# A change to a kernel

A Trainium2 kernel in raw Bass. Each change is traced through the code before it is run; then its result is given, and at the end why.

## The inputs

From the reference program:

~~~python
kernel_name = 'mk_gnn_preln_d4_gnn_r8_87c4cf'
~~~

The reference program's inputs, by name, type and shape:

~~~text
x: float32 [6250, 128]
src: int32 [206250]
dst: int32 [206250]
edge_attr_128: float32 [206250, 128]
edge_attr_2: float32 [206250, 2]
edge_weight: float32 [206250]
L1_gnn_mW1: float32 [258, 128]
L1_gnn_mb1: float32 [128]
L1_gnn_mW2: float32 [128, 128]
L1_gnn_mb2: float32 [128]
L1_gnn_uW1: float32 [256, 128]
L1_gnn_ub1: float32 [128]
L1_gnn_uW2: float32 [128, 128]
L1_gnn_ub2: float32 [128]
L1_gnn_gamma: float32 [128]
L1_gnn_beta: float32 [128]
L2_gnn_weight: float32 [128, 128]
L2_gnn_bias: float32 [128]
L3_gnn_W1: float32 [3, 128, 128]
L3_gnn_b1: float32 [3, 128]
L3_gnn_g1: float32 [3, 128]
L3_gnn_be1: float32 [3, 128]
L3_gnn_W2: float32 [3, 128, 128]
L3_gnn_b2: float32 [3, 128]
L3_gnn_g2: float32 [3, 128]
L3_gnn_be2: float32 [3, 128]
~~~

## The kernel

This version passes the check below. Parts that the changes do not touch are left out, as marked.

~~~python
from contextlib import ExitStack
import concourse.bass as bass
from concourse import mybir
FP32 = mybir.dt.float32
I32 = mybir.dt.int32
ALU = mybir.AluOpType
ACT = mybir.ActivationFunctionType
ENG = mybir.EngineType
NODES = 6250
EDGES = 206250
F = 128
P = 128
BLOCKS = -(-NODES // P)
# ... lines 14 to 16 left out
SG = -(-(TILES + BLOCKS - 1) // P)
TROWS = SG * P
STEPS = TROWS
U = 16
QUAD = 4
# ... lines 22 to 25 left out
PARTS = 3
KA = 2 * PARTS * PARTS
STAGED = 1 + 4 * BODIES
EPS = 1e-5
FAR = 1 << 20
LAYERS = 3
CHUNK = 4
# ... lines 33 to 49 stand in the diff
RUN = HALF + 1
SUP = 2 * P
SUPS = TROWS * P // SUP
WCH = 5
WGC = WG // WCH
SPECIAL = TROWS
assert WCH * WGC == WG and BODIES * U == STEPS and CHUNKS * CHUNK + 1 == BLOCKS and CHUNKS % 2 == 0 and TROWS >= TILES
def build_gnn(nc, x, rec, dst_rows, ends, sup_ends, attr128, attr2, mW1, mb1, mW2, mb2, uW1, ub1, uW2, ub2, gamma, beta,
              W2g, bias2g, L3W1T, L3b1, L3g1, L3be1, L3W2T, L3b2, L3g2, L3be2, out):
    ctx = ExitStack()
    with ctx:
        def sb(name, shape, dt=FP32):
            return ctx.enter_context(nc.sbuf_tensor(name, shape, dt))
        def sem(name):
            return ctx.enter_context(nc.semaphore(name))
        flag_tab = nc.dram_tensor("flag_tab", (1, 1), I32).ap()
        weight_mat = nc.dram_tensor("weight_mat", (BLOCKS, P, NP), FP32).ap()
        count_mat = nc.dram_tensor("count_mat", (BLOCKS, P, NP), BF16).ap()
        step_tab = nc.dram_tensor("step_tab", (2, AHEAD + TROWS), I32).ap()
        body_tab = nc.dram_tensor("body_tab", (2, BODIES + 1, 32), I32).ap()
# ... lines 70 to 73 left out
        X = sb("X", [P, BLOCKS, F])
        H = sb("H", [P, BLOCKS, F])
        ACC = sb("ACC", [P, BLOCKS, 2 * F + 1])
        T1 = sb("T1", [P, BLOCKS, F])
        BIG = sb("BIG", [P, 2 * NP])
        HT = BIG[:, 0:NP]
        T2 = BIG[:, NP:2 * NP]
        def of_big(at, n):
            return BIG[:, at:at + n], at + n
        G_, at = of_big(0, U * F)
        HE_, at = of_big(at, U * (2 * F + 1))
        DT_, at = of_big(at, 2 * QUAD * P)
        D_, at = of_big(at, U * P)
        RELB_, at = of_big(at, U * P // 2)
        A18_, at = of_big(at, U * P // 2)
        assert at <= 2 * NP
        G = G_.rearrange("p (s f) -> p s f", f=F)
        HE = HE_.rearrange("p (s f) -> p s f", f=2 * F + 1)
        DT = DT_.rearrange("p (s f) -> p s f", f=QUAD * P)
        D = [D_[:, k * P:(k + 1) * P] for k in range(U)]
# ... lines 94 to 97 left out
        REL = REL_WT[:, 0:TROWS]
        WT = REL_WT[:, TROWS:2 * TROWS]
        IDX = sb("IDX", [P, QUADS, QUAD], I32)
        T1f = T1[:, :, :].rearrange("p b f -> p (b f)")
        ACCf = ACC[:, :, :].rearrange("p b f -> p (b f)")
        LO = T1f[:, 0:WINDOWS // 2].bitcast(BF16)
        CODE = T1f[:, WINDOWS // 2:WINDOWS].bitcast(BF16)
        WW = BIG[:, 2 * NP - WINDOWS:2 * NP]
        TD = ACCf[:, 0:WG * SUP]
        RB = ACCf[:, 0:WG * WN * RUN * 3].rearrange("p (g j c r) -> p g j c r", j=WN, c=RUN, r=3)
        TJ = BIG[:, 0:WGC * SUPS].rearrange("p (k c) -> p k c", c=SUPS)
        DLBI = BIG[:, WGC * SUPS:(WGC + 1) * SUPS].bitcast(I32)
        DLB = BIG[:, (WGC + 1) * SUPS:(WGC + 2) * SUPS]
        LOF = BIG[:, 0:WG * P].rearrange("p (g j c) -> p g j c", j=WN, c=HALF)
        CODEF = BIG[:, WG * P:2 * WG * P].rearrange("p (g j c) -> p g j c", j=WN, c=HALF)
        WF = T1f[:, NP - WG * P:NP].rearrange("p (g j c) -> p g j c", j=WN, c=HALF)
# ... lines 114 to 125 stand in the diff
        AT = T1f[:, NP - SG * 2 * P:NP]
        ATv = AT.rearrange("p (g e c) -> p g e c", e=P, c=2)
        PT = BIG[:, 2 * NP - SG * PARTS * P:2 * NP].bitcast(BF16).rearrange("p (g k e) -> p g k e", k=2 * PARTS, e=P)
        WB = [ACCf[:, k * NP:(k + 1) * NP] for k in range(2)]
        CB = [HT.bitcast(BF16)[:, k * NP:(k + 1) * NP] for k in range(2)]
        WIN = [BIG[:, k * NP:(k + 1) * NP] for k in range(2)]
        HP = BIG[:, 0:3 * NP // 2].bitcast(BF16).rearrange("p (b k f) -> p b k f", k=3, f=F)
        CIN = [BIG[:, 3 * NP // 2:2 * NP].bitcast(BF16), REL_WT[:, 0:NP // 2].bitcast(BF16)]
# ... lines 134 to 136 left out
        iotai = T1[:, 1, :].bitcast(I32)
# ... lines 138 to 142 left out
        wpart = [sb(f"wpart{k}", [P, F], BF16) for k in range(PARTS)]
        wmask = sb("wmask", [P, PARTS + 1])
# ... lines 145 to 158 left out
        w2i = sb("w2i", [P, WG], I32)
        wnode = sb("wnode", [P, WN, WG])
        tw = sb("tw", [P, WG])
        twi = sb("twi", [P, WG], I32)
        wstart = sb("wstart", [P, WN, WG], I32)
        held = sb("held", [P, WN, WG])
        over = sb("over", [P, WG])
        flag = sb("flag", [1, 1], I32)
        WS = sb("WS", [P, 2, WPB])
        iotab = sb("iotab", [P, P], BF16)
        iotab1 = sb("iotab1", [P, P], BF16)
        thr = sb("thr", [P, BLOCKS - 1])
        thrb = sb("thrb", [P, BLOCKS - 1])
        dlasti = sb("dlasti", [P, SG], I32)
        dlast = sb("dlast", [P, SG])
        svec = sb("svec", [P, SG])
        sveci = sb("sveci", [P, SG], I32)
# ... lines 176 to 179 left out
        tsi = sb("tsi", [P, SG], I32)
        bsi = sb("bsi", [P, SG], I32)
        esi = sb("esi", [P, SG], I32)
        es2i = sb("es2i", [P, SG], I32)
        ST = sb("ST", [P, BLOCKS, 6])
        MV = sb("MV", [P, BLOCKS, 2])
        rstd = sb("rstd", [P, BLOCKS])
        nmr = sb("nmr", [P, BLOCKS])
        rcnt = sb("rcnt", [P, BLOCKS])
        cn = sb("cn", [P, BLOCKS])
        RS = BIG[:, 2 * NP - SG * 3 * P:2 * NP].rearrange("p (g c r) -> p g c r", c=P, r=3)
# ... lines 191 to 197 stand in the diff
        dlast_in = sem("dlast_in")
        cmp_ready, tau_ready, steps_ready = sem("cmp_ready"), sem("tau_ready"), sem("steps_ready")
        step_rows_out, regs_in = sem("step_rows_out"), sem("step_regs_in")
        rows_gathered, rel_ready = sem("step_rows_gathered"), sem("rel_rows_ready")
        turned, turn_copied = sem("step_rows_turned"), sem("step_table_copied")
        table_out = sem("gather_table_stored")
# ... lines 204 to 234 left out
        hot_ready, hot_plain = sem("window_onehots_ready"), sem("window_plain_onehots_ready")
        part_staged = sem("block_weight_part_staged")
        group_ps, group_out, count_out = sem("group_in_psum"), sem("group_weights_copied"), sem("group_counts_copied")
# ... lines 238 to 240 left out
        wsum_ps, wsum_used, csum_ps, osum_ready = sem("dense_sum_ready"), sem("dense_sum_used"), sem("count_sum_ready"), sem("out_sum_ready")
# ... lines 242 to 260 left out
        def pipeline(eng, lag, values, position):
            got = values(0, U)
            for q in range(QUADS):
                position(0, q, got, lambda part, q=q: q >= part)
            with eng.Fori(1, BODIES) as i:
                got = values(i, U)
                for q in range(QUADS):
                    position(i, q, got, lambda part: True)
            if lag:
                got = values(BODIES, lag * QUAD)
                for q in range(lag):
                    position(BODIES, q, got, lambda part, q=q: q < part)
        def wait_alone(eng, signal, value):
            eng.wait_ge(signal, value)
            eng.sem_inc(waits_passed, 1)
# ... lines 276 to 279 left out
        def registers(engine, row, i, top, lag=0, n=U):
            _, values = nc.values_load_multi_w_load_instructions(
                row[bass.ds(i, 1), AHEAD - lag:AHEAD - lag + n], engines=[engine], min_val=0, max_val=top,
                skip_runtime_bounds_check_because="computed on the chip, at most the last block or tile")
# ... lines 284 to 288 left out
        def bank(pair, par, nb):
            return PS[pair + par][:, 0:nb * P]
        def bank3(pair, par, nb):
            return bank(pair, par, nb).rearrange("p (b f) -> p b f", f=F)
# ... lines 293 to 297 left out
        def staggered(eng, stages):
# ... lines 299 to 301 left out
                    if 0 <= b - lag < BLOCKS:
                        body(b - lag, (b - lag) % 2, (b - lag) // 2)
            for b in range(2 * head):
                apart(b)
            with eng.Fori(head, BLOCKS // 2) as i:
                for u in range(2):
                    for lag, body in stages:
# ... lines 309 to 314 stand in the diff
            eng.wait_ge(flag_out, 16)
            return nc.values_load(flag_tab[0:1, 0:1], engines=[engine], min_val=0, max_val=P * WG)
        def two_ways(eng, overfull, dense, general):
            with eng.If(overfull == 0):
                dense()
            with eng.Else():
                general()
# ... lines 322 to 324 left out
        block = ctx.enter_context(nc.Block())
        @block.sync
        def _(sp):
            sp.dma_start(DLBI, sup_ends.broadcast_to([P, SUPS])).then_inc(dlb_in, 16)
            sp.dma_start(dlasti[:, :], ends).then_inc(dlast_in, 16)
            sp.dma_start(X[:, 0:BLOCKS - 1, :], x[0:(BLOCKS - 1) * P, :].rearrange("(b p) f -> p b f", p=P)).then_inc(x_in, 16)
            sp.wait_ge(acc_ready, 1)
            sp.dma_start(X[0:LAST, BLOCKS - 1, :], x[(BLOCKS - 1) * P:NODES, :]).then_inc(x_in, 16)
            for to, of in ((mW1s[:, 0:F], mW1[0:F, :]), (mW1s[:, F:2 * F], mW1[F:2 * F, :]),
                           *((wc[j * 6 + c * 3:j * 6 + c * 3 + 3, :], mW1[2 * F + c:2 * F + c + 1, :].broadcast_to([3, F])) for j in range(PARTS) for c in range(2)),
# ... lines 335 to 339 left out
                if to.tensor is wc:
                    sp.wait_ge(a18_clear, 1)
                sp.dma_start(to, of).then_inc(weights_in, 16)
# ... lines 343 to 348 left out
            for k in range(2):
                sp.dma_start(body_tab[k, 0:BODIES, 0:AHEAD], step_tab[k, 0:STEPS].rearrange("(i u) -> i u", u=U)[:, 0:AHEAD]).then_inc(regs_in, 16)
                sp.dma_start(body_tab[k, 0:BODIES, AHEAD:AHEAD + U], step_tab[k, AHEAD:AHEAD + STEPS].rearrange("(i u) -> i u", u=U)).then_inc(regs_in, 16)
                sp.dma_start(body_tab[k, BODIES:BODIES + 1, 0:AHEAD], step_tab[k:k + 1, STEPS:STEPS + AHEAD]).then_inc(regs_in, 16)
            sp.wait_ge(relh_ready, 1)
            sp.dma_start(rel_tab[0, :].rearrange("(g p c) -> p g c", p=P, c=P), RELH).then_inc(rel_out, 16)
            sp.wait_ge(flag_ready, 1)
# ... lines 356 to 362 stand in the diff
                block_pairs(sp, store_block)
                sp.wait_ge(mat_out[0], 32 * 25)
                sp.wait_ge(mat_out[1], 32 * 24)
            def load_weights(base):
                def body(b, par, i):
                    sp.wait_ge(wsum_ps, base * BLOCKS + b + 1)
                    sp.dma_start(WIN[par], weight_mat[b, :, :]).then_inc(wblk_in[par], 16)
                block_pairs(sp, body)
            def load_counts(l):
                sp.wait_ge(wsum_used, 2 * BLOCKS + 2)
# ... lines 373 to 386 left out
            two_ways(sp, overfull, store_blocks, lambda: general_table(H, h_ready, C1))
# ... lines 388 to 399 left out
            with sp.Fori(0, LAYERS) as l:
                wait_alone(sp, layer_used, l)
                wait_alone(sp, gelu_done, l * BLOCKS)
                for to, of in ((lw1[:, :], L3W1T[bass.ds(l * F, F), :]), (lw2[:, :], L3W2T[bass.ds(l * F, F), :]),
# ... lines 404 to 407 left out
                    sp.dma_start(to, of).then_inc(layer_in, 16)
                sp.wait_ge(slots_free, STEPS + U)
                sp.wait_ge(h_ready, 4 * C1)
                two_ways(sp, overfull, lambda: load_counts(l), lambda: general_table(H, gelu_done, l * BLOCKS))
            sp.wait_ge(out_ready, 1)
            node_store(sp, out, X, out_stored)
            sp.wait_ge(out_stored, 32)
        @block.gpsimd
        def _(pool):
# ... lines 417 to 425 left out
            pool.iota(w2i[:, :], pattern=[[WN * P, WG]], base=0, channel_multiplier=WN).then_inc(consts, 1)
            def chunk_of(j):
                return range(j * WGC, (j + 1) * WGC)
            for j in range(WCH):
                pool.wait_ge(tw_ready, j + 1)
                for g in chunk_of(j):
                    pool.indirect_dma_start(TD[:, g * SUP:(g + 1) * SUP].bitcast(I32), None, dst_rows, bass.IndirectOffsetOnAxis(ap=twi[:, g:g + 1], axis=0)
                                            ).then_inc(chunk_in[j], 16)
            pool.wait_ge(steps_ready, 1)
            for g in range(SG):
                pool.indirect_dma_start(RS[:, g, :, :].rearrange("p c r -> p (c r)").bitcast(I32), None, rec.rearrange("t c r -> t (c r)"),
# ... lines 437 to 441 left out
            for j in range(WN):
                for k in range(WCH):
                    pool.wait_ge(wstart_ready, j * WCH + k + 1)
                    for g in chunk_of(k):
                        pool.indirect_dma_start(RB[:, g, j, :, :].rearrange("p c r -> p (c r)").bitcast(I32), None, rec.rearrange("t c r -> (t c) r"),
                                                bass.IndirectOffsetOnAxis(ap=wstart[:, j, g:g + 1], axis=0)).then_inc(chunk_in[k], 16)
            pool.sem_inc(slots_free, U)
            pool.sem_inc(general_slots, SLOTS)
            pool.wait_ge(wcopied, WCOPIES)
            def staged_block(b, par, i):
                at = bass.ds(b * WPB, WPB)
# ... lines 453 to 455 left out
                pool.tensor_copy(WST[:, par, 0, :, :], over4(LO[:, at]))
                pool.tensor_copy(WST[:, par, 1, :, :], over4(CODE[:, at]))
                pool.tensor_copy(WST[:, par, 2, :, :], over4(WW[:, at])).then_inc(part_staged, 1)
                wait_alone(pool, part_staged, b * 5 + 1)
                pool.tensor_tensor(WS[:, 0, :], WW[:, at], first(2), ALU.subtract).then_inc(part_staged, 1)
# ... lines 461 to 467 left out
                pool.sem_inc(ws_ready, 1)
# ... lines 469 to 475 left out
            def gathers(table, at, staged, slots, done):
                stage(0, 0, staged)
                with pool.Fori(0, BODIES) as i:
                    for q in range(QUADS):
                        stage(i * U + (q + 1) * QUAD, (q + 1) % QUADS, staged)
                        pool.wait_ge(staged, at * STAGED + (i * 4 + q + 1))
                        wait_alone(pool, slots, at * STEPS + (i * U + (q + 1) * QUAD))
# ... lines 483 to 486 left out
                wait_alone(pool, staged, (at + 1) * STAGED)
            def general(at):
                wait_alone(pool, general_out, (at + 1) * 32)
                gathers(tables[0], at, general_staged, general_slots, general_gathered)
            nothing = lambda: pool.sem_inc(waits_passed, 1)
# ... lines 492 to 501 left out
            pool.sem_inc(idx_free, 1)
# ... lines 503 to 508 left out
        def _(act):
            for s in copied:
                if s not in (q_sb, agg_sb, o_sb, sup_sb):
                    act.sem_inc(s, 1)
# ... lines 513 to 515 left out
            def relu_norm(n):
                act.wait_ge(norm_ready, n)
                def body(c, nb, par):
                    for j in range(nb):
                        b = c * CHUNK + j
                        last = act.activation(H[:, b, :], X[:, b, :], ACT.Relu, bias=nmr[:, bass.ds(b, 1)], scale=rstd[:, bass.ds(b, 1)])
                    last.then_inc(h_ready, 1)
                chunks(act, body)
            def copy_out(ready, done, to, pair, func=ACT.Copy, base=0, as_blocks=False, **kw):
                def body(c, nb, par):
                    act.wait_ge(ready, base + c + 1)
                    if as_blocks:
                        act.activation(blk(to, c, nb), bank3(pair, par, nb), func, **kw).then_inc(done, 1)
                    else:
                        act.activation(cols(to, c, nb), bank(pair, par, nb), func, **kw).then_inc(done, 1)
# ... lines 531 to 534 left out
            for k in range(3 * SG):
                act.wait_ge(turned, k + 1)
                act.activation((SRC, REL, WT)[k % 3][:, k // 3 * P:(k // 3 + 1) * P], PS[k % 4][:, 0:P], ACT.Copy).then_inc(turn_copied, 1)
            act.activation(RELH, RELF, ACT.Copy).then_inc(relh_ready, 1)
            act.wait_ge(at_gathered, 16 * SG)
            for k in range(PARTS - 1):
                if k:
                    act.wait_ge(at_rest, 2 * k)
                for c in range(2):
                    act.activation(PT[:, :, c * PARTS + k, :], ATv[:, :, :, c], ACT.Copy).then_inc(at_high, 1)
            act.wait_ge(at_rest, 2 * (PARTS - 1))
            for j in range(PARTS):
                act.dma_start(at_tab[:, j * 2 * PARTS:(j + 1) * 2 * PARTS, :].rearrange("(g p) k e -> p g (k e)", p=P),
                              PT.rearrange("p g k e -> p g (k e)")).then_inc(at_out, 16)
            act.wait_ge(at_out, 16 * PARTS)
            act.wait_ge(step_rows_out, 48)
            for k in range(WCOPIES):
# ... lines 552 to 569 stand in the diff
                act.wait_ge(mat_out[1], 32 * 24)
            act.wait_ge(rel_out, 16)
            overfull = flag_of(ENG.Activation, act)
            two_ways(act, overfull, copied_blocks, lambda: act.sem_inc(waits_passed, 1))
            stds(2)
            relu_norm(2)
            copy_out(hT_ps, hT_sb, HT, 0)
            copy_out(p_ps, p_sb, T2n, 2, as_blocks=True)
            act.wait_ge(table_out, 32)
            def stage(col, q):
                act.activation(IDX[:, q, :], SRC[:, bass.ds(col, QUAD)], ACT.Copy).then_inc(staged, 1)
# ... lines 581 to 597 left out
            act.wait_ge(at_out, 16 * PARTS)
# ... lines 599 to 615 left out
            def parts(l):
                def first(c, nb, par):
                    act.activation(HP[:, bass.ds(c * CHUNK, nb), 0, :], blk(H, c, nb), ACT.Copy).then_inc(part1, 1)
                def second(c, nb, par):
                    act.wait_ge(part2, l * C1 + c + 1)
                    act.activation(HP[:, bass.ds(c * CHUNK, nb), 1, :], ACC[:, bass.ds(c * CHUNK, nb), 0:F], ACT.Copy).then_inc(part3, 1)
# ... lines 622 to 625 left out
            with act.Fori(0, LAYERS) as l:
                done = lambda v: l * BLOCKS + (v + 1)
                def turned_sum(v, par, _):
# ... lines 629 to 631 left out
                    act.activation(NB_OT[par], PS[2][:, 0:P], ACT.Copy).then_inc(oT_sb, 1)
# ... lines 633 to 643 left out
                def layer_out(v, par, _):
                    act.wait_ge(yn_ready, done(v))
                    act.activation(H[:, v, :], NB_Y[par], ACT.Gelu).then_inc(gelu_done, 1)
                two_ways(act, overfull, lambda: parts(l), lambda: act.sem_inc(waits_passed, 1))
# ... lines 648 to 650 left out
        def _(pe):
            pe.wait_ge(consts, 5)
            pe.wait_ge(fill_ready, 2)
            for g in range(SG):
                pe.wait_ge(cmp_ready, g + 1)
                mm = pe.matmul(PS[7][:, 0:BLOCKS - 1], ones[:, :], cmp[:, g, :], start=(g == 0), stop=(g == SG - 1))
            mm.then_inc(tau_ready, 1)
# ... lines 658 to 663 left out
            for k in range(WCOPIES):
# ... lines 665 to 668 left out
                for g in range(k // 3 * 4, min(k // 3 * 4 + 4, WG)):
                    of = (LOF, CODEF, WF)[k % 3][:, g, :, :].rearrange("p j c -> p (j c)")
                    mm = pe.transpose(PS[k % 4][:, g % 4 * P:(g % 4 + 1) * P], of, ident[:, :])
                mm.then_inc(wturned, 1)
            pe.wait_ge(over_ready, 1)
            pe.matmul(PS[7][0:1, 0:1], ones[:, 0:1], over[:, 0:1], start=True, stop=True).then_inc(over_ps, 1)
            pe.wait_ge(flag_out, 16)
            pe.wait_ge(wcopied, WCOPIES)
# ... lines 677 to 704 stand in the diff
                return some
            def built_blocks():
                windows(0, 0, lambda q: None)
                with pe.Fori(0, BLOCKS // 2) as i:
                    windows(i * 2 + 1, 1, block_products(i * 2, 0))
                    windows(i * 2 + 2, 0, block_products(i * 2 + 1, 1))
                last = block_products(BLOCKS - 1, 0)
                for q in range(GROUPS):
                    last(q)
            overfull = flag_of(ENG.PE, pe)
            def weight_products(base, array):
                def body(b, par, i):
                    pe.wait_ge(wblk_in[par], (i + 1) * 16)
                    pe.wait_ge(wsum_used, base * BLOCKS + b + 1)
                    for h in range(BLOCKS):
                        mm = pe.matmul(PS[par][:, 0:F], WIN[par][:, h * P:(h + 1) * P], array[:, h, :], start=(h == 0), stop=(h == BLOCKS - 1))
                    mm.then_inc(wsum_ps, 1)
                block_pairs(pe, body)
            def step_sums(at):
                with pe.Fori(0, BODIES) as i:
                    for u in range(U):
                        pe.wait_ge(general_gathered[u % SLOTS], (at * BODIES + i) * 32 + 16 * (u // SLOTS + 1))
                        pe.wait_ge(general_hot, at * STEPS + (i * U + u + 1))
                        pe.matmul(PS[4 + u % 4][:, 0:F], D[u % 4], G[:, u % SLOTS, :], start=True, stop=True).then_inc(general_sum, 1)
            def turn(ready, offset, ps, sb_, array, pair, base=0):
                def body(c, nb, par):
                    pe.wait_ge(ready, c + offset)
                    pe.wait_ge(sb_, base + c)
                    for j in range(nb):
                        mm = pe.transpose(PS[pair + par][:, j * P:(j + 1) * P], array[:, c * CHUNK + j, :], ident[:, :])
                    mm.then_inc(ps, 1)
                chunks_of_pe(body)
            def times(ready, offset, ps, sb_, arrayT, weights, pair, base=0, bias=None):
                def body(c, nb, par):
                    pe.wait_ge(ready, c + offset)
                    pe.wait_ge(sb_, base + c)
                    for j in range(nb):
                        to = PS[pair + par][:, j * P:(j + 1) * P]
                        if bias is not None:
                            pe.matmul(to, ones[0:1, :], bias, start=True, stop=False)
                        mm = pe.matmul(to, arrayT[:, bass.ds((c * CHUNK + j) * P, P)], weights, start=bias is None, stop=True)
                    mm.then_inc(ps, 1)
                chunks_of_pe(body)
            pe.wait_ge(weights_in, 16 * 20)
            pe.sem_inc(wsum_ps, 2)
            pe.wait_ge(h_ready, C1)
            two_ways(pe, overfull, built_blocks, lambda: step_sums(0))
            turn(h_ready, C1 + 1, hT_ps, hT_sb, H, 0)
            def pq(c, nb, par):
# ... lines 754 to 756 left out
                for j in range(nb):
                    lhs = HT[:, bass.ds((c * CHUNK + j) * P, P)]
                    pe.matmul(PS[2 + par][:, j * P:(j + 1) * P], lhs, mW1s[:, 0:F], start=True, stop=True)
                    mm = pe.matmul(PS[4 + par][:, j * P:(j + 1) * P], lhs, mW1s[:, F:2 * F], start=True, stop=True)
                mm.then_inc(p_ps, 1)
# ... lines 762 to 764 left out
            def pe_quad(i, q, b, on):
                if on(0):
# ... lines 767 to 771 left out
                    for u in range(QUAD):
                        to = PS[q % 2][:, u * F:(u + 1) * F]
                        pe.matmul(to, DT[:, q % 2, u * P:(u + 1) * P], T1[:, b[q * QUAD + u], :], start=True, stop=False)
                        pe.matmul(to, A18[:, q, u * P:(u + 1) * P], w18[:, :], start=False, stop=False)
                        mm = pe.matmul(to, ident[:, :], G[:, q * QUAD + u, :], start=False, stop=True)
                    mm.then_inc(pre_ps, 1)
# ... lines 778 to 786 left out
            turn(h_ready, C1 + 1, hT_ps, hT_sb, H, 0, base=C1)
# ... lines 788 to 798 left out
            turn(h_ready, 2 * C1 + 1, hT_ps, hT_sb, H, 0, base=2 * C1)
# ... lines 800 to 802 left out
            with pe.Fori(0, LAYERS) as l:
                done = lambda v: l * BLOCKS + (v + 1)
                def products(b, par, i):
# ... lines 806 to 808 left out
                    for h in range(BLOCKS):
                        mm = pe.matmul(PS[par][:, 0:3 * F], CIN[par][:, h * P:(h + 1) * P], HP[:, h, :, :].rearrange("p k f -> p (k f)"),
                                       start=(h == 0), stop=(h == BLOCKS - 1))
                    mm.then_inc(csum_ps, 1)
# ... lines 813 to 844 left out
        def _(dve):
            links = [0]
            def link(ins):
                ins.then_inc(link_done, 1)
                links[0] += 1
                dve.wait_ge(link_done, links[0])
            for s in (q_sb, agg_sb, o_sb, sup_sb):
                dve.sem_inc(s, 1)
# ... lines 853 to 856 left out
            def statistics(array, n, wait=None):
# ... lines 858 to 860 left out
                steps = (lambda: dve.tensor_tensor(MV[:, :, 0], ST[:, :, 1], ST[:, :, 4], ALU.add),
# ... lines 862 to 865 left out
                         lambda: dve.scalar_tensor_tensor(MV[:, :, 1], ST[:, :, 2], 1.0 / F, MV[:, :, 1], ALU.mult, ALU.add))
# ... lines 867 to 869 left out
            def rstds(n):
# ... lines 871 to 873 left out
                dve.scalar_tensor_tensor(nmr[:, :], MV[:, :, 0], -1.0, rstd[:, :], ALU.mult, ALU.mult).then_inc(norm_ready, 1)
            dve.memset(wc[:, :], 0.0).then_inc(a18_clear, 1)
            link(dve.memset(X[:, BLOCKS - 1, :], 0.0))
            dve.sem_inc(acc_ready, 1)
            dve.wait_ge(consts, 5)
            link(dve.tensor_copy(iota[:, :], iotai[:, :]))
            link(dve.tensor_copy(iotab[:, :], iotai[:, :]))
            link(dve.tensor_copy(svec[:, :], sveci[:, :]))
            link(dve.tensor_copy(wnode[:, 0, :], w2i[:, :]))
            dve.tensor_scalar(wnode[:, 1, :], wnode[:, 0, :], 1.0, None, ALU.add)
            dve.tensor_scalar(iotab1[:, :], iota[:, :], 1.0, None, ALU.add)
            dve.tensor_scalar(thrb[:, :], iota[:, 0:BLOCKS - 1], 1.0, float(P), ALU.add, ALU.mult)
# ... lines 886 to 888 left out
            link(dve.tensor_copy(DLB, DLBI))
            for k in range(WCH):
                for n in range(WGC):
                    g = k * WGC + n
                    last = dve.tensor_scalar(TJ[:, n, :], DLB, wnode[:, 0, g:g + 1], None, ALU.is_lt, ALU.add, accum_out=tw[:, g:g + 1])
                link(last)
                dve.tensor_copy(chunk(twi, k), chunk(tw, k)).then_inc(tw_ready, 1)
            dve.wait_ge(dlast_in, 16)
            link(dve.tensor_copy(dlast[:, :], dlasti[:, :]))
# ... lines 898 to 900 left out
            link(dve.scalar_tensor_tensor(thr[:, :], iota[:, 0:BLOCKS - 1], 1.0, PS[7][:, 0:BLOCKS - 1], ALU.add, ALU.add))
            for g in range(SG):
                last = dve.tensor_scalar(cmp[:, g, :], thr[:, :], svec[:, g:g + 1], None, ALU.is_le, ALU.add, accum_out=bs[:, g:g + 1])
            link(last)
            link(dve.tensor_tensor(ts[:, :], svec[:, :], bs[:, :], ALU.subtract))
            dve.tensor_scalar(es[:, :], ts[:, :], float(P), float(EDGES - P), ALU.mult, ALU.min)
            link(dve.tensor_scalar(b128[:, :], ts[:, :], float(TILES - 1), float(SPECIAL - TILES + 1), ALU.is_equal, ALU.mult))
            link(dve.tensor_tensor(b128[:, :], b128[:, :], ts[:, :], ALU.add))
            link(dve.tensor_copy(tsi[:, :], b128[:, :]))
            dve.tensor_scalar(b128[:, :], bs[:, :], float(P), None, ALU.mult)
            link(dve.tensor_copy(bsi[:, :], bs[:, :]))
            link(dve.tensor_copy(esi[:, :], es[:, :]))
            dve.tensor_scalar(es2i[:, :], es[:, :], 2.0, None, ALU.mult).then_inc(steps_ready, 1)
            for k in range(WCH):
                dve.wait_ge(chunk_in[k], 16 * WGC)
                for n in range(WGC):
                    g = k * WGC + n
                    tile = TD[:, g * SUP:(g + 1) * SUP]
                    last = dve.tensor_scalar(tile, tile.bitcast(I32), wnode[:, 0, g:g + 1], None, ALU.is_lt, ALU.add, accum_out=over[:, g:g + 1])
                link(last)
                link(dve.scalar_tensor_tensor(chunk(tw, k), chunk(tw, k), float(SUP), chunk(over, k), ALU.mult, ALU.add))
                dve.tensor_copy(chunk(wstart[:, 0, :], k), chunk(tw, k)).then_inc(wstart_ready, 1)
            dve.sem_inc(td_counted, 1)
            dve.wait_ge(x_in, 32)
            statistics(X, 1)
            rstds(1)
            for g in range(SG):
                dve.wait_ge(rows_gathered, 16 * SG)
                dve.tensor_copy(SRCF[:, g, :], RS[:, g, :, 0].bitcast(I32)).then_inc(rel_ready, 1)
                dve.tensor_scalar(RELF[:, g, :], RS[:, g, :, 1].bitcast(I32), b128[:, g:g + 1], None, ALU.subtract).then_inc(rel_ready, 1)
            dve.wait_ge(weights_in, 16 * 20)
            for j in range(PARTS):
                link(dve.tensor_scalar(wmask[:, j:j + 1], svec[:, 0:1], float(j * 2 * PARTS), None, ALU.is_ge))
                link(dve.tensor_scalar(wmask[:, PARTS:PARTS + 1], svec[:, 0:1], float((j + 1) * 2 * PARTS), None, ALU.is_lt))
                link(dve.tensor_tensor(wmask[:, j:j + 1], wmask[:, j:j + 1], wmask[:, PARTS:PARTS + 1], ALU.mult))
            for j in range(PARTS):
                link(dve.tensor_copy(wpart[j][:, :], wc[:, :]))
                link(dve.tensor_tensor(wc[:, :], wc[:, :], wpart[j][:, :], ALU.subtract))
            link(dve.tensor_scalar(wc[:, :], wpart[0][:, :], wmask[:, 0:1], None, ALU.mult))
            link(dve.scalar_tensor_tensor(wc[:, :], wpart[1][:, :], wmask[:, 1:2], wc[:, :], ALU.mult, ALU.add))
            link(dve.scalar_tensor_tensor(w18[:, :], wpart[2][:, :], wmask[:, 2:3], wc[:, :], ALU.mult, ALU.add))
            for k in range(PARTS - 1):
                dve.wait_ge(at_high, 2 * (k + 1))
                for c in range(2):
                    to = PT[:, :, c * PARTS + PARTS - 1, :] if k else ATv[:, :, :, c]
                    dve.tensor_tensor(to, ATv[:, :, :, c], PT[:, :, c * PARTS + k, :], ALU.subtract).then_inc(at_rest, 1)
            dve.wait_ge(turned, 3 * SG)
            dve.wait_ge(relh_ready, 1)
            for j in range(WN):
                for k in range(WCH):
                    dve.wait_ge(chunk_in[k], 16 * WGC * (j + 2))
                    for g in range(k * WGC, (k + 1) * WGC):
                        own = RB[:, g, j, :, 1]
                        last = dve.tensor_scalar(own, own.bitcast(I32), wnode[:, j, g:g + 1], None, ALU.is_equal, ALU.add, accum_out=held[:, j, g:g + 1])
                    link(last)
                    if j + 1 < WN:
                        link(dve.tensor_tensor(chunk(tw, k), chunk(tw, k), chunk(held[:, j, :], k), ALU.add))
                        dve.tensor_copy(chunk(wstart[:, j + 1, :], k), chunk(tw, k)).then_inc(wstart_ready, 1)
                    part = slice(k * WGC, (k + 1) * WGC)
# ... lines 960 to 969 stand in the diff
                                   accum_out=over[:, 0:1]))
            dve.sem_inc(over_ready, 1)
            dve.wait_ge(over_ps, 1)
            dve.tensor_copy(flag[:, :], PS[7][0:1, 0:1]).then_inc(flag_ready, 1)
            dve.wait_ge(wcopied, WCOPIES)
            def across(row, n):
                return row[:, 0:n].rearrange("p (a c j) -> p a c j", a=1, j=4).broadcast_to([P, HW, n // 4, 4])
            def along(par, k, g, n):
                return WST[:, par, k, g * HW:(g + 1) * HW, :].rearrange("p w (a j) -> p w a j", a=1).broadcast_to([P, HW, n // 4, 4])
            def four(to):
# ... lines 980 to 986 stand in the diff
                    k = g % HSLOTS
# ... lines 988 to 998 stand in the diff
                onehots(1, 1, False)
                with dve.Fori(1, BLOCKS // 2) as i:
                    onehots(i * 2, 0, True)
                    onehots(i * 2 + 1, 1, True)
                onehots(BLOCKS - 1, 0, True)
                added(BLOCKS - 2, 1)
                added(BLOCKS - 1, 0)
                dve.wait_ge(wsum_used, BLOCKS + 2)
            dve.sem_inc(hot_ready, 2 * HOTS)
            overfull = flag_of(ENG.DVE, dve)
            def weight_sums(base, array):
                def body(b, par, i):
                    dve.wait_ge(wsum_ps, base * BLOCKS + b + 3)
                    dve.tensor_tensor(array[:, b, :], array[:, b, :], PS[par][:, 0:F], ALU.add).then_inc(wsum_used, 1)
                block_pairs(dve, body)
                dve.wait_ge(wsum_used, (base + 1) * BLOCKS + 2)
            def rest_parts(l):
                def rest1(c, nb, par):
                    dve.wait_ge(part1, l * C1 + c + 1)
                    dve.tensor_tensor(ACC[:, bass.ds(c * CHUNK, nb), 0:F], blk(H, c, nb), HP[:, bass.ds(c * CHUNK, nb), 0, :], ALU.subtract).then_inc(part2, 1)
# ... lines 1019 to 1024 left out
            def onehot(i, u, weighted, slots=4, signal=general_hot):
                col = bass.ds(i * U + u, 1)
                return dve.tensor_scalar(D[u % slots], iota[:, :], REL[:, col], WT[:, col] if weighted else None,
                                         ALU.is_equal, ALU.mult if weighted else ALU.bypass).then_inc(signal, 1)
            def accumulate(i, u, at, to, width, sums, slots):
                dve.wait_ge(sums, at * STEPS + (i * U + u + 1))
                dve.wait_ge(slots, at * STEPS + (i * U + u + SLOTS))
                dve.tensor_tensor(to, to, PS[4 + u % 4][:, 0:width], ALU.add).then_inc(slots, 1)
            def pass_sums(at, array, weighted):
                with dve.Fori(0, BODIES) as i:
                    b = registers(ENG.DVE, blk_row, i, BLOCKS - 1)
                    for u in range(U + 2):
                        if u < U:
                            onehot(i, u, weighted)
                        if u >= 2:
                            accumulate(i, u - 2, at, array[:, b[u - 2], :], F, general_sum, general_slots)
                wait_alone(dve, general_slots, (at + 1) * STEPS + SLOTS)
            dve.wait_ge(h_ready, C1)
            two_ways(dve, overfull, built_blocks, lambda: pass_sums(0, X, True))
            statistics(X, 2)
            rstds(2)
            def q_out(c, nb, par):
                dve.wait_ge(p_ps, c + 1)
                for j in range(nb):
                    last = dve.tensor_tensor(T1[:, c * CHUNK + j, :], PS[4 + par][:, j * P:(j + 1) * P], bc["mb1"][:, :], ALU.add)
                last.then_inc(q_sb, 1)
# ... lines 1051 to 1054 left out
            dve.wait_ge(at_out, 16 * PARTS)
            link(dve.memset(ACC[:, :, :], 0.0))
            dve.sem_inc(acc_ready, 1)
            def dve_quad(i, q, b, on):
                def step_onehot(u):
                    if on(0):
                        last = dve.tensor_scalar(D[q * QUAD + u], iota[:, :], REL[:, bass.ds(i * U + q * QUAD + u, 1)], None, ALU.is_equal)
                        if u == QUAD - 1:
                            last.then_inc(onehot_ready, 1)
                def step_sum(u):
                    if on(2):
                        to = ACC[:, b[q * QUAD + u], :]
                        dve.wait_ge(sum_ready, i * U + ((q - 2) * QUAD + u + 1))
                        dve.wait_ge(slots_free, i * U + ((q - 2) * QUAD + u + U))
                        dve.tensor_tensor(to, to, PS[4 + u][:, 0:2 * F + 1], ALU.add).then_inc(slots_free, 1)
                if on(0):
# ... lines 1071 to 1073 left out
                    dve.tensor_scalar(DT[:, q % 2, :], RELB[:, q, :], svec[:, 0:1], None, ALU.is_equal).then_inc(dt_ready, 1)
# ... lines 1075 to 1084 left out
            link(dve.tensor_scalar(rcnt[:, :], ACC[:, :, ONE], 1.0, None, ALU.max))
            link(dve.reciprocal(rcnt[:, :], rcnt[:, :]))
            link(dve.tensor_tensor(cn[:, :], ACC[:, :, ONE], rcnt[:, :], ALU.mult))
            def mean_hidden(c, nb, par):
                for j in range(nb):
                    b = c * CHUNK + j
                    last = dve.tensor_scalar(ACC[:, b, 0:F], ACC[:, b, 0:F], rcnt[:, bass.ds(b, 1)], None, ALU.mult)
                last.then_inc(s_ready, 1)
            chunks(dve, mean_hidden)
            def agg_out(c, nb, par):
                dve.wait_ge(agg_ps, c + 1)
                for j in range(nb):
                    b = c * CHUNK + j
                    last = dve.scalar_tensor_tensor(ACC[:, b, 0:F], bc["mb2"][:, :], cn[:, bass.ds(b, 1)], PS[2 + par][:, j * P:(j + 1) * P], ALU.mult, ALU.add)
                last.then_inc(agg_sb, 1)
            chunks(dve, agg_out)
            wide = lambda n, nb: bc[n][:, :].rearrange("p (a f) -> p a f", a=1).broadcast_to([P, nb, F])
            def residual(c, nb, par):
                dve.tensor_tensor(blk(H, c, nb), blk(H, c, nb), wide("ub2", nb), ALU.add).then_inc(s_ready, 1)
# ... lines 1104 to 1106 left out
            def upd_out(c, nb, par):
                dve.wait_ge(o_ps, c + 1)
                dve.tensor_tensor(blk(T1, c, nb), bank3(0, par, nb), blk(H, c, nb), ALU.add).then_inc(o_sb, 1)
# ... lines 1110 to 1113 left out
            def normed(n, to, signal, base):
                wait_alone(dve, norm_ready, n)
                def body(c, nb, par):
                    for j in range(nb):
                        b = c * CHUNK + j
                        last = dve.tensor_scalar(to[:, b, :], to[:, b, :], MV[:, b, 0:1], rstd[:, bass.ds(b, 1)], ALU.subtract, ALU.mult)
                    last.then_inc(signal, 1)
                chunks(dve, body)
            def times_plus(array, scale, shift, plus, signal_a, a0, signal_b):
                def one(c, nb, par):
                    dve.tensor_tensor(blk(array, c, nb), blk(array, c, nb), wide(scale, nb), ALU.mult).then_inc(signal_a, 1)
                def two(c, nb, par):
                    dve.wait_ge(signal_a, a0 + c + 1)
                    dve.tensor_tensor(blk(array, c, nb), blk(array, c, nb), wide(shift, nb) if plus is None else blk(plus, c, nb),
                                      ALU.add).then_inc(signal_b, 1)
# ... lines 1129 to 1133 left out
            def add_to_x(c, nb, par):
                dve.wait_ge(o_sb, c + C1 + 2)
                dve.tensor_tensor(blk(X, c, nb), blk(X, c, nb), blk(T1, c, nb), ALU.add).then_inc(s_ready, 1)
# ... lines 1137 to 1144 left out
            def bias_init(c, nb, par):
                dve.tensor_copy(blk(H, c, nb), wide("bias2g", nb)).then_inc(s_ready, 1)
# ... lines 1147 to 1150 left out
            def relu_to_x(c, nb, par):
                dve.scalar_tensor_tensor(blk(X, c, nb), blk(H, c, nb), 0.0, blk(X, c, nb), ALU.max, ALU.add).then_inc(s_ready, 1)
# ... lines 1153 to 1157 left out
            with dve.Fori(0, LAYERS) as l:
# ... lines 1159 to 1161 left out
                def out_sum(v, par, _):
                    if again(v):
                        dve.wait_ge(oT_ps, done(v - 2))
                    dve.tensor_tensor(NB_O[par], H[:, v, :], ACC[:, v, F:2 * F], ALU.add).then_inc(csum_part, 1)
                    dve.wait_ge(csum_ps, done(v))
                    for n, k in enumerate((2, 1, 0)):
                        dve.wait_ge(csum_part, (l * BLOCKS + v) * 3 + (n + 1))
                        dve.tensor_tensor(NB_O[par], NB_O[par], PS[par][:, k * F:(k + 1) * F], ALU.add).then_inc(osum_ready if k == 0 else csum_part, 1)
# ... lines 1170 to 1183 left out
                def shift_h(v, par, _):
                    if again(v):
                        dve.wait_ge(yn_ready, done(v - 2))
                    dve.tensor_tensor(NB_S[par], H[:, v, :], bc["be2"][:, :], ALU.add).then_inc(h_shifted, 1)
                def norm_z(v, par, _):
# ... lines 1189 to 1193 left out
                    dve.tensor_scalar(NB_Z[par], PS[4 + par][:, 0:F], MV[:, par, 0:1], rstd[:, par:par + 1], ALU.subtract, ALU.mult).then_inc(zn_ready, 1)
                def norm_y(v, par, _):
# ... lines 1196 to 1200 left out
                    dve.tensor_scalar(NB_Y[par], PS[6 + par][:, 0:F], MV[:, 2 + par, 0:1], rstd[:, 2 + par:3 + par], ALU.subtract, ALU.mult).then_inc(y_normed, 1)
                    dve.wait_ge(y_normed, done(v))
                    dve.tensor_tensor(NB_Y[par], NB_Y[par], bc["g2"][:, :], ALU.mult).then_inc(y_scaled, 1)
                    dve.wait_ge(y_scaled, done(v))
                    dve.wait_ge(h_shifted, done(v))
                    dve.tensor_tensor(NB_Y[par], NB_Y[par], NB_S[par], ALU.add).then_inc(yn_ready, 1)
# ... lines 1207 to 1211 left out
                def general():
                    def out_init(c, nb, par):
                        dve.tensor_tensor(blk(T1, c, nb), blk(H, c, nb), ACC[:, bass.ds(c * CHUNK, nb), F:2 * F], ALU.add).then_inc(agg_sb, 1)
# ... lines 1215 to 1219 left out
                dve.sem_inc(layer_used, 1)
            dve.wait_ge(gelu_done, LAYERS * BLOCKS)
            def final(c, nb, par):
                dve.tensor_tensor(blk(X, c, nb), blk(X, c, nb), blk(H, c, nb), ALU.add).then_inc(s_ready, 1)
            chunks(dve, final)
            dve.wait_ge(s_ready, 8 * C1)
            dve.sem_inc(out_ready, 1)
# ... lines 1227 to 1257 left out
~~~

## The check

Each version is built for the chip and then run in the instruction-level simulator with its race detector on. The run must end, and the outputs must be finite and agree with the reference within bounds. A version can fail by a data race, a semaphore race, a deadlock, NaN or inf, wrong values, a read of memory that it has not written, or a refusal by the build. The simulator fills memory that was never written with NaN and refuses most reads of bytes that still belong to an earlier tile. The race detector takes semaphore waits and drains, with what follows from them, as order. Queue order serves between TensorE's matmuls and transposes, except in the row-tile case below; on another engine it does not order a compute instruction's write after an earlier compute instruction's read, whatever the distance. It also counts as data races, when nothing orders them, two engines on one PSUM bank and 32-partition quadrant, reads included; two matmuls from different row tiles of one tiling mode into one bank and quadrant; and two Pool instructions in which different Q7 cores both read or both write the same 16 partitions, the cores being counted from each operand's start partition. A wait on an engine's compute instruction covers its earlier compute instructions. Most reads of SBUF or PSUM bytes last written under another tensor's name are refused, padding included.

## Change 1, to the kernel above

~~~diff
--- before.py
+++ after.py
@@ -33,17 +33,16 @@
 CHUNKS = BLOCKS // CHUNK
 C1 = CHUNKS + 1
 WN = 2
-WCOLS = WN * BLOCKS
 WPB = P // WN
 WINDOWS = BLOCKS * WPB
 WG = -(-WINDOWS // P)
 QW = 4
-RING = 4
+RING = 3
 GROUPS = WPB // QW
 HW = 8
 HOTS = WPB // HW
 HSLOTS = 2
-WPAD = 4 * -(-WCOLS // 4)
+WPAD = 4 * -(-BLOCKS // 4)
 BF16 = mybir.dt.bfloat16
 NP = BLOCKS * P
 HALF = P // WN
@@ -114,12 +113,13 @@
         def hots(flat, slots, c):
             return flat.bitcast(BF16).rearrange("p (s k w c) -> p s k w c", s=HSLOTS, k=slots, w=HW)
         OA_, at = of_big(NP, HSLOTS * HW * P // 2)
-        OR_, at = of_big(at, HSLOTS * HW * WPAD // 2)
+        OR_, at = of_big(at, HSLOTS * HW * 2 * WPAD // 2)
         WST_, at = of_big(at, 2 * (2 + PARTS) * WPB * 2)
         assert at <= 2 * NP - WINDOWS
-        OW_ = T1f[:, WINDOWS:WINDOWS + HSLOTS * PARTS * HW * WPAD // 2]
-        assert WINDOWS + HSLOTS * PARTS * HW * WPAD // 2 <= NP
-        OA, OR, OW = hots(OA_, 1, P), hots(OR_, 1, WPAD), hots(OW_, PARTS, WPAD)
+        OW_ = T1f[:, WINDOWS:WINDOWS + HSLOTS * (PARTS - 1) * HW * WPAD // 2]
+        assert WINDOWS + HSLOTS * (PARTS - 1) * HW * WPAD // 2 <= NP
+        OA, OW = hots(OA_, 1, P), hots(OW_, PARTS - 1, WPAD)
+        OX = OR_.bitcast(BF16).rearrange("p (s w k c) -> p s w k c", s=HSLOTS, w=HW, k=2)
         WST = WST_.bitcast(BF16).rearrange("p (a k w j) -> p a k w j", a=2, k=2 + PARTS, w=WPB)
         RELH0 = WG * WN * RUN * 3
         RELH = ACCf[:, RELH0:RELH0 + TROWS // 2].bitcast(BF16).rearrange("p (g c) -> p g c", c=P)
@@ -191,7 +191,8 @@
         RELF = BIG[:, 0:SG * P].rearrange("p (g c) -> p g c", c=P)
         SRCF = BIG[:, SG * P:2 * SG * P].rearrange("p (g c) -> p g c", c=P)
         cmp = T2[:, 2 * SG * P:2 * SG * P + SG * (BLOCKS - 1)].rearrange("p (g b) -> p g b", b=BLOCKS - 1)
-        PS = [ctx.enter_context(nc.psum_tensor(f"ps{k}", [P, 512], FP32)) for k in range(8)]
+        PP = [ctx.enter_context(nc.psum_tensor(f"ps{k}", [P, 2, 512], FP32)) for k in range(4)]
+        PS = [PP[k // 2][:, k % 2, :] for k in range(8)]
         waits_passed = sem("waits_passed")
         fill_ready, consts, ident_zero = sem("fill_ready"), sem("consts"), sem("ident_zero")
         x_in, weights_in, layer_in = sem("x_in"), sem("weights_in"), sem("layer_weights_in")
@@ -309,6 +310,10 @@
                         body(i * 2 + (u - lag), (u - lag) % 2, i + (u - lag) // 2)
             for b in range(BLOCKS - 1, BLOCKS + max(lag for lag, _ in stages)):
                 apart(b)
+        def group_bank(q):
+            return PP[1 if q == GROUPS - 1 else q % 3]
+        def copies_needed(q):
+            return q + (2 if q in (1, GROUPS - 1) else 1)
         def again(v):
             return not isinstance(v, int) or v >= 2
         def flag_of(engine, eng):
@@ -356,7 +361,7 @@
             sp.dma_start(flag_tab, flag[:, :]).then_inc(flag_out, 16)
             overfull = flag_of(ENG.SP, sp)
             def store_block(b, par, i):
-                sp.wait_ge(group_out, (b + 1) * GROUPS + 4)
+                sp.wait_ge(group_out, (b + 1) * GROUPS + RING)
                 sp.dma_start(weight_mat[b, :, :], WB[par]).then_inc(mat_out[par], 16)
                 sp.dma_start(count_mat[b, :, :], CB[par]).then_inc(mat_out[par], 16)
             def store_blocks():
@@ -552,18 +557,17 @@
                 which, n = k % 3, min(4 * P, WINDOWS - k // 3 * 4 * P)
                 act.wait_ge(wturned, k + 1)
                 act.activation((LO, CODE, WW)[which][:, k // 3 * 4 * P:k // 3 * 4 * P + n], PS[k % 4][:, 0:n], ACT.Copy).then_inc(wcopied, 1)
-            act.sem_inc(group_out, 4)
-            act.sem_inc(count_out, 2)
+            act.sem_inc(group_out, RING)
+            act.sem_inc(count_out, RING)
             act.sem_inc(wsum_used, 2)
             def group_copies(b, par, i):
                 act.wait_ge(mat_out[par], i * 32)
                 act.wait_ge(wsum_ps, b + 1)
                 for q in range(GROUPS):
                     act.wait_ge(group_ps, b * GROUPS + q + 1 + RING)
-                    for pair, to, done in ((q % 2, CB[par], count_out), (4 + q % 4, WB[par], group_out)):
-                        act.activation(
-                            to.rearrange("p (h d) -> p h d", d=P)[:, :, q * QW * WN:(q + 1) * QW * WN].rearrange("p h (w j) -> p h w j", j=WN),
-                            PS[pair][:, 0:QW * WCOLS].rearrange("p (w h j) -> p h w j", w=QW, j=WN), ACT.Copy).then_inc(done, 1)
+                    for k, to, done in ((0, CB[par], count_out), (1, WB[par], group_out)):
+                        act.activation(to.rearrange("p (h d) -> p h d", d=P)[:, :, q * QW * WN:(q + 1) * QW * WN].rearrange("p h (w j) -> p h w j", j=WN),
+                                       group_bank(q)[:, :, 0:2 * QW * BLOCKS].rearrange("p j (w k h) -> p k h w j", w=QW, k=2)[:, k, :, :, :], ACT.Copy).then_inc(done, 1)
             def copied_blocks():
                 block_pairs(act, group_copies)
                 act.wait_ge(mat_out[0], 32 * 25)
@@ -677,28 +681,32 @@
             pe.sem_inc(group_ps, RING)
             def windows(b, par, products):
                 for q in range(GROUPS):
-                    g, half = q // 2, q % 2
+                    g, s = q // 2, q // 2 % HSLOTS
                     pe.wait_ge(hot_ready, (b + 2) * HOTS + g + 1)
-                    pe.wait_ge(count_out, b * GROUPS + q + 1)
-                    pe.wait_ge(group_out, b * GROUPS + q + 1)
+                    pe.wait_ge(count_out, b * GROUPS + copies_needed(q))
+                    pe.wait_ge(group_out, b * GROUPS + copies_needed(q))
                     for j in range(QW):
-                        w = half * QW + j
-                        one = OA[:, g % HSLOTS, 0, w, :]
-                        pe.matmul(PS[q % 2][:, j * WCOLS:(j + 1) * WCOLS], one, OR[:, g % HSLOTS, 0, w, 0:WCOLS], start=True, stop=True)
+                        w = q % 2 * QW + j
                         for k in range(PARTS):
-                            mm = pe.matmul(PS[4 + q % 4][:, j * WCOLS:(j + 1) * WCOLS], one, OW[:, g % HSLOTS, k, w, 0:WCOLS],
-                                           start=(k == 0), stop=(k == PARTS - 1))
+                            for half in range(WN):
+                                rows = slice(half * HALF, (half + 1) * HALF)
+                                to = group_bank(q)[:, half, j * 2 * BLOCKS:(j + 1) * 2 * BLOCKS].rearrange("p (k c) -> p k c", k=2)
+                                if k == 0:
+                                    hot = OX[rows, s, w, :, 0:BLOCKS]
+                                else:
+                                    to, hot = to[:, 1, :], OW[rows, s, k - 1, w, 0:BLOCKS]
+                                mm = pe.matmul(to, OA[rows, s, 0, w, :], hot, start=(j == k == 0), stop=(j == QW - 1 and k == PARTS - 1), tile_position=(half * HALF, 0))
                     mm.then_inc(group_ps, 1)
                     products(q)
             def block_products(b, par):
                 lead, share = 2, 7
                 def some(q):
                     if q == lead:
-                        pe.wait_ge(group_out, (b + 1) * GROUPS + 4)
+                        pe.wait_ge(group_out, (b + 1) * GROUPS + RING)
                         pe.wait_ge(wsum_used, b + 1)
                     if q >= lead:
                         for h in range((q - lead) * share // 2, (q - lead + 1) * share // 2):
-                            mm = pe.matmul(PS[2 + par][:, 0:F], WB[par][:, h * P:(h + 1) * P], H[:, h, :], start=(h == 0), stop=(h == BLOCKS - 1))
+                            mm = pe.matmul(PS[6 + par][:, 0:F], WB[par][:, h * P:(h + 1) * P], H[:, h, :], start=(h == 0), stop=(h == BLOCKS - 1))
                         if q == GROUPS - 1:
                             mm.then_inc(wsum_ps, 1)
                 assert (GROUPS - lead) * share // 2 == BLOCKS
@@ -960,10 +968,10 @@
                     number = RB[:, part, j, 0:HALF, 0].bitcast(I32)
                     low, code = LOF[:, part, j, :], CODEF[:, part, j, :]
                     dve.tensor_scalar(low.bitcast(I32), number, P - 1, None, ALU.bitwise_and)
-                    link(dve.tensor_scalar(code.bitcast(I32), number, 7, 1, ALU.logical_shift_right, ALU.logical_shift_left))
+                    link(dve.tensor_scalar(code.bitcast(I32), number, 7, None, ALU.logical_shift_right))
                     dve.tensor_copy(low, low.bitcast(I32))
                     dve.tensor_copy(WF[:, part, j, :], RB[:, part, j, 0:HALF, 2])
-                    last = dve.scalar_tensor_tensor(code, code.bitcast(I32), float(j + 1), RB[:, part, j, 0:HALF, 1], ALU.add, ALU.mult)
+                    last = dve.scalar_tensor_tensor(code, code.bitcast(I32), 1.0, RB[:, part, j, 0:HALF, 1], ALU.add, ALU.mult)
                     if j == WN - 1:
                         last.then_inc(wcode_ready, 1)
             link(dve.tensor_scalar(held[:, :, :].rearrange("p j g -> p (j g)"), held[:, :, :].rearrange("p j g -> p (j g)"), HALF + 0.5, None, ALU.is_gt, ALU.add,
@@ -980,7 +988,7 @@
                 return to.rearrange("p w (c j) -> p w c j", j=4)
             def added(b, par):
                 dve.wait_ge(wsum_ps, b + 3)
-                dve.tensor_tensor(X[:, b, :], X[:, b, :], PS[2 + par][:, 0:F], ALU.add).then_inc(wsum_used, 1)
+                dve.tensor_tensor(X[:, b, :], X[:, b, :], PS[6 + par][:, 0:F], ALU.add).then_inc(wsum_used, 1)
             def onehots(b, par, late):
                 wait_alone(dve, ws_ready, b + 1)
                 for g in range(HOTS):
@@ -988,11 +996,12 @@
                     if late and g == HOTS // 2:
                         added(b - 2, par)
                     dve.wait_ge(group_ps, b * GROUPS + (2 * g + RING - 2))
-                    dve.tensor_tensor(four(OR[:, k, 0, :, :]), across(iotab1, WPAD), along(par, 1, g, WPAD), ALU.is_equal).then_inc(hot_plain, 1)
+                    dve.tensor_tensor(four(OX[:, k, :, 0, :]), across(iotab1, WPAD), along(par, 1, g, WPAD), ALU.is_equal).then_inc(hot_plain, 1)
                     dve.tensor_tensor(four(OA[:, k, 0, :, :]), across(iotab, P), along(par, 0, g, P), ALU.is_equal)
                     dve.wait_ge(hot_plain, b * HOTS + g + 1)
                     for part in range(PARTS):
-                        last = dve.tensor_tensor(four(OW[:, k, part, :, :]), four(OR[:, k, 0, :, :]), along(par, 2 + part, g, WPAD), ALU.mult)
+                        to = OW[:, k, part - 1, :, :] if part else OX[:, k, :, 1, :]
+                        last = dve.tensor_tensor(four(to), four(OX[:, k, :, 0, :]), along(par, 2 + part, g, WPAD), ALU.mult)
                     last.then_inc(hot_ready, 1)
             def built_blocks():
                 onehots(0, 0, False)
~~~

### Trace

**Step 1. The diff, hunk by hunk.**
- Constants: `WCOLS` goes, `RING` 4→3, `WPAD` follows `BLOCKS`.
- Views: `OR` becomes `OX`, holding plain and first weighted part side by side. `OW` keeps two parts.
- PSUM: four `[P, 2, 512]` tensors `PP`, with `PS[k]` a view of each half.
- New `group_bank` and `copies_needed`.
- `store_block` threshold 4→`RING`.
- ACT: `group_out` and `count_out` are primed with 3, and the copies read two banks at once.
- PE `windows`: 64-row tiles, one bank per half, one start per bank. Products move from `PS[2 + par]` to `PS[6 + par]`.
- DVE: `code` loses its shift left and its `j` term. `added` reads `PS[6 + par]`. `onehots` writes `OX`/`OW`.

**Step 2. Sizes.** BLOCKS = 49, NP = 6272, WPB = 64, WINDOWS = 3136, GROUPS = 16, HOTS = 8, WPAD = 52. `OA_` runs 6272..7296. `OR_` takes 2·8·2·52/2 = 832, so ends at 8128. `WST_` takes 2·5·64·2 = 1280, so ends at 9408. The assert allows 12544 − 3136 = 9408: equality, which holds, and `WW` starts exactly there. `OW_` is 2·2·8·52/2 = 832 words, 3136..3968, inside its old range. `OX` has 2·8·2·52 = 1664 bf16, matching. PSUM: 4 · 4 KiB = 16 KiB, all eight banks, each pair aligned.

**Step 3. Does the shifted region touch data in flight?** `PT` and `RS` occupy the tail of `BIG`, and `OX` at 7296..8128 can meet them. ACT does `act.wait_ge(at_out, 16 * PARTS)` before the `wcopied` copies, and DVE does `dve.wait_ge(wcopied, WCOPIES)` before any one-hot. `LOF`, `CODEF` and `WF` were read by the transposes which `wcopied` follows. Ordered.

**Step 4. Are the codes right?** Old column: block·2 + j, plus 1. New: `number` >> 7, plus 1, times own, so 1..49 or 0. `iotab1` holds 1..52 over WPAD, so 0 matches nothing. Node j of a window sits on partitions j·64..j·64+63, because `LOF` is transposed as `(j c)`. The new matmul takes `rows = slice(half * HALF, (half + 1) * HALF)` and sends it to bank `half`. So j has moved from the column to the bank, and the product is unchanged: partition = low source bits, column = source block.

**Step 5. One group by hand.** q = 0, j = 0, k = 0: half 0 writes `PP[0][:, 0, 0:98]` as [128, 2, 49] from `OX[0:64, 0, 0, :, 0:49]`; half 1 writes `PP[0][:, 1, 0:98]` from rows 64..127. Operands begin at 0 or 64, agreeing with `tile_position=(half * HALF, 0)`. For k = 1, 2 the target is columns 49..97, from `OW[..., k - 1, ...]`. j = 3 ends at column 392, below 512. Shapes match.

**Step 6. Does one start per bank suffice?** `start=(j == k == 0)` is true for j = 0, k = 0 only, once in each half. The Trainium skill's PSUM page says that such a matmul clears the bits over the whole bank on the quadrants written, and that later ones overwrite where clear and add where set. M = 128 covers all four quadrants. At j = 1, k = 0, columns 98..195 are clear, so it overwrites; k = 1 and 2 find 147..195 set and add. At j = 0, k = 1, columns 49..97 were set by the first. Product matmuls interleaved by `products(q)` begin only in banks 6 and 7, so they clear nothing here. Correct sums.

**Step 7. Row tiles in one bank?** Half 0 always writes even banks, half 1 odd banks, so two row tiles never share a bank. Full-array products use banks 6 and 7. The only `group_ps` increment is on the last matmul (half 1). Does it cover half 0? The Trainium skill's TensorE page states that matmuls complete in program order, and the check lets a wait on an engine's compute instruction cover its earlier compute instructions. Covered.

**Step 8. Bank reuse.** Pairs by q: 0,1,2,0,1,2,…; 12→0, 13→1, 14→2, 15→1; next block 0→0, 1→1, 2→2. With 3 primed, a wait for b·16 + q + 1 means all copies through group q − 3. q = 3: copy 0 done, right. q = 15 waits for b·16 + 17, hence 14 copies, including 13: right. Next q = 0 waits b·16 + 1: previous copies 0..13, including 12: right. q = 1 waits b·16 + 3: all of the previous block, including 15: right. q = 2 likewise covers 14. At b = 0, q = 1 asks for 3, which the priming gives. Both semaphores are raised only by ACT, in sequence.

**Step 9. Other counts on the ring.** ACT waits `b * GROUPS + q + 1 + RING` and PE primes `group_ps` with RING, so it matches group q. DVE waits b·16 + 2g + RING − 2: groups through 2g − 3, which are the readers of slot g − 2. The same chain covers DVE's own earlier reads of `OX[..., 0, :]`, since PE waited on `hot_ready` of g − 2. `store_block` and `block_products` wait (b + 1)·16 + 3: every weight copy of block b. Each count copy precedes its weight copy on ACT, so it is covered.

**Step 10. A cycle?** `windows(b)` at q = 1 needs ACT to finish block b − 1. ACT there needs `wsum_ps` ≥ b, primed by 2, so products up to b − 3, issued in `windows(b-2)`. At q = 3 it needs ACT's first copy of block b, hence products b − 2, finished in `windows(b-1)`. `added(b - 2, par)` halfway through `onehots(b)` needs those same products. Products of b − 1 need `wsum_used` ≥ b, adds through b − 3, done in `onehots(b-1)`. No cycle; block 48 drains through `last`.

**Step 11. ACT copy.** The source is `[:, :, 0:392]` regrouped to k, h, w, j, then indexed: [128, 49, 4, 2] with steps 1, 98, 512. The destination is [128, 49, 4, 2] with steps 128, 2, 1 at q·8. Three free dims. The Advanced Engine Details page allows one instruction to read several PSUM banks. All 392 columns of both banks are written. While ACT reads one pair, PE writes another pair or 6/7.

**Step 12. Banks 6 and 7.** `PS[7]` held the `over` sum. DVE copies it before `flag_ready`, and PE waits `flag_out` first, so block 1's product is safe. PE rewrites `PS[6 + par]` after `wsum_used` ≥ b + 1, meaning add b − 2 is done. Afterwards `turn` into banks 0/1 follows `h_ready`, behind the last adds, and the last product waited for all copies.

**Step 13. DVE operands.** `four(OX[:, k, :, 0, :])` is [128, 8, 13, 4], matching `across(iotab1, 52)` and `along`. Part 0 goes to `OX[..., 1, :]`, parts 1 and 2 to `OW` 0 and 1. The multiply follows the `hot_plain` wait. The shift with second op None has the same form as the `bitwise_and` line; both are integer operations on int32.

**Step 14. Weighing.** No fault was met. The riskiest new access is group 15's write into pair 1, only two groups after 13; `q + (2 if q in (1, GROUPS - 1) else 1)` closes it. Some doubt remains over hidden lines that might depend on the ring or on `PS` being tensors. The forecast is a pass.

Verdict before the run: it passes the check (chance of passing: 85 in 100).

### Result

The version passed the check. It also gave the right result on a Trainium2 chip.

## Why change 1 passed

A near version failed with a data race:

~~~text
PsumBankConflict: PSUM bank conflict (core 0): PE WRITE(ps0) and the earlier Activation READ(ps0) both use PSUM bank 0, partitions 0-31, and nothing orders them: the earlier instruction is Activation instruction #180 and engine PE is only synchronized with Activation instructions through #178.
Prior Instruction I-1870 : ACT Activation out=[dt.float32@ACC_set+6384:[[12593, 128], [128, 49], [1, 8]]] in=[dt.float32@ps0_set+49:[[1024, 128], [1, 49], [98, 4], [512, 2]], 0, 1, 0] func=ActivationFunctionType.Copy  update:S[group_weights_copied]++1
[cut]
~~~

From that version to this one:

~~~diff
--- before.py
+++ after.py
@@ -311,6 +311,8 @@
             for b in range(BLOCKS - 1, BLOCKS + max(lag for lag, _ in stages)):
                 apart(b)
-        def group_bank(par, q):
-            return PP[(GROUPS * par + q) % 3]
+        def group_bank(q):
+            return PP[1 if q == GROUPS - 1 else q % 3]
+        def copies_needed(q):
+            return q + (2 if q in (1, GROUPS - 1) else 1)
         def again(v):
             return not isinstance(v, int) or v >= 2
@@ -566,5 +568,5 @@
                     for k, to, done in ((0, CB[par], count_out), (1, WB[par], group_out)):
                         act.activation(to.rearrange("p (h d) -> p h d", d=P)[:, :, q * QW * WN:(q + 1) * QW * WN].rearrange("p h (w j) -> p h w j", j=WN),
-                                       group_bank(par, q)[:, :, 0:2 * QW * BLOCKS].rearrange("p j (w k h) -> p k h w j", w=QW, k=2)[:, k, :, :, :], ACT.Copy).then_inc(done, 1)
+                                       group_bank(q)[:, :, 0:2 * QW * BLOCKS].rearrange("p j (w k h) -> p k h w j", w=QW, k=2)[:, k, :, :, :], ACT.Copy).then_inc(done, 1)
             def copied_blocks():
                 block_pairs(act, group_copies)
@@ -682,6 +684,6 @@
                     g, s = q // 2, q // 2 % HSLOTS
                     pe.wait_ge(hot_ready, (b + 2) * HOTS + g + 1)
-                    pe.wait_ge(count_out, b * GROUPS + q + 1)
-                    pe.wait_ge(group_out, b * GROUPS + q + 1)
+                    pe.wait_ge(count_out, b * GROUPS + copies_needed(q))
+                    pe.wait_ge(group_out, b * GROUPS + copies_needed(q))
                     for j in range(QW):
                         w = q % 2 * QW + j
@@ -689,5 +691,5 @@
                             for half in range(WN):
                                 rows = slice(half * HALF, (half + 1) * HALF)
-                                to = group_bank(par, q)[:, half, j * 2 * BLOCKS:(j + 1) * 2 * BLOCKS].rearrange("p (k c) -> p k c", k=2)
+                                to = group_bank(q)[:, half, j * 2 * BLOCKS:(j + 1) * 2 * BLOCKS].rearrange("p (k c) -> p k c", k=2)
                                 if k == 0:
                                     hot = OX[rows, s, w, :, 0:BLOCKS]
~~~

The easiest place to break is the block boundary. There are three PSUM pairs in the ring but 16 groups per block, and 16 is not a multiple of 3. With `RING = 3` primed, a wait for `b * GROUPS + q + 1` covers copies only through group q − 3. That is enough only if each pair was last used at least three groups earlier.

The near version chose `PP[(GROUPS * par + q) % 3]`. Even to odd blocks runs on: 15 uses pair 0, then 16 uses pair 1. Odd to even does not: group 14 of an odd block uses pair 30 % 3 = 0, and group 0 of the next block also uses pair 0. Its wait for b·16 + 1 covers the previous groups only through 13. The message names a PE write to `ps0` against Activation #180, a `group_weights_copied` copy from `ps0`, with PE synchronized only through #178. That is likely the weight copy of group 14, with group 13's as #178.

Here `PP[1 if q == GROUPS - 1 else q % 3]` makes every block alike. Group 0 follows group 12 on pair 0. Group 15 follows 13, and group 1 follows 15, and for these two `copies_needed` asks one copy more: b·16 + 17 and b·16 + 3. The deciding rule, from the check and the PSUM page, is that two engines on one bank and quadrant must be ordered.

The trace in hindsight. The forecast was right. Step 8 decided it: it walked the pairs over the block edge and matched each to its wait, and the near version's message is about just that edge. Recounting gives the same numbers: group 15 waits for 14 copies of its block, group 0 for the previous block's 0 to 13, and groups 1 and 2 for all of it. The passing result settles the doubt about left-out lines that might depend on the old ring or on `PS` being separate tensors.

To carry over. When a ring of PSUM banks is shortened to a count that does not divide the groups per block, list which group last used each bank across every kind of block boundary, even to odd and odd to even, and compare that with the copy count the wait really covers.
